# A change to a kernel

A Trainium2 kernel in Tile for eight cores. Each change is traced through the code before it is run; then its result is given, and at the end why.

## The inputs

From the reference program:

~~~python
kernel_name = 'mk_prb_d1_jaxref_r2_17cfbd'
~~~

The reference program's inputs, by name, type and shape, before any split over the cores:

~~~text
L0_attn_x: bfloat16 [4, 2048, 512]
L0_attn_wq: bfloat16 [512, 512]
L0_attn_wk: bfloat16 [512, 512]
L0_attn_wv: bfloat16 [512, 512]
L0_attn_wo: bfloat16 [512, 512]
L0_ffn_Wq: bfloat16 [512, 512]
L0_ffn_bq: bfloat16 [512]
L0_ffn_Wk: bfloat16 [512, 512]
L0_ffn_bk: bfloat16 [512]
L0_ffn_Wv: bfloat16 [512, 512]
L0_ffn_bv: bfloat16 [512]
L0_ffn_Wp: bfloat16 [512, 512]
L0_ffn_bp: bfloat16 [512]
L0_ffn_Wr: bfloat16 [15, 512]
L0_ffn_br: bfloat16 [15]
L0_ffn_Ws: bfloat16 [2, 512]
L0_ffn_bs: bfloat16 [2]
L0_ffn_temperature: bfloat16 [16, 1, 1]
L0_ffn_query_embedding: bfloat16 [16, 1, 32]
~~~

## The kernel

This version passes the check below.

~~~python
import contextlib
import math
from collections import deque
import numpy as np
import concourse.bass as bass
import concourse.tile as tile
from concourse import mybir
from concourse.replica_groups import get_cc_xor_peer_info
F32 = mybir.dt.float32
BF = mybir.dt.bfloat16
AF = mybir.ActivationFunctionType
OP = mybir.AluOpType
AX = mybir.AxisListType
D = 512
HD = 32
NH = 8
HC = NH * HD
T = 2048
NT = T // 128
CH = ("core_a", "core_b")
EPS_ATT = 1e-6
EPS_LN = 1e-5
KB = 1024
EXP_SHIFT = 50.0
DEN_MIN, DEN_MAX = 1e-27, 1e30
def BC(ap, axis, n):
    shape = list(ap.shape)
    shape[axis] = n
    return ap.broadcast_to(shape)
def input_shard_spec():
    spec = {"L0_attn_x": (CH, None, None)}
    for k in ("wq", "wk", "wv"):
        spec["L0_attn_" + k] = (None, "hbm")
    for k in ("Wq", "Wk", "Wv"):
        spec["L0_ffn_" + k] = ("hbm", None)
    for k in ("bq", "bv"):
        spec["L0_ffn_" + k] = ("hbm",)
    for k in ("temperature", "query_embedding"):
        spec["L0_ffn_" + k] = ("hbm", None, None)
    return spec
def kernel(tc, ins, outs):
    nc = tc.nc
    out = outs[0]
    x = ins["L0_attn_x"]
    groups = [list(range(8))]
    pe, dve, act, pool, sp = nc.tensor, nc.vector, nc.scalar, nc.gpsimd, nc.sync
    with contextlib.ExitStack() as es:
        def sb(name, bufs=1):
            return es.enter_context(tc.sbuf_pool(name=name, bufs=bufs))
        const, big, ov = sb("const"), sb("big"), sb("ov")
        wk1, wk2, wk3 = sb("wk1", 1), sb("wk2", 2), sb("wk3", 3)
        pqr, pqn, pp = sb("pqr", 3), sb("pqn", 2), sb("pp", 4)
        pl, pat, pst = sb("pl", 4), sb("pat", 10), sb("pst", 12)
        ps_s = es.enter_context(tc.psum_pool(name="ps_s", bufs=2))
        ps_a = es.enter_context(tc.psum_pool(name="ps_a", bufs=1))
        ps_o = es.enter_context(tc.psum_pool(name="ps_o", bufs=1))
        fixed = contextlib.ExitStack()
        fixed.enter_context(tc.manual_schedule())
        def rowb(src, n):
            return BC(src.rearrange("(o n) -> o n", o=1), 0, 128)
        def ctile(shape, dt, name):
            return const.tile(shape, dt, name=name)
        xq = [ov.tile([128, 4, D], BF, name=f"xq{i}", offset=4 * i * KB) for i in range(4)]
        tmpb = ctile([128, NH], BF, "tmpb")
        qe = ctile([NH, HD], BF, "qe")
        bqb, bvb, bpb = ctile([128, HC], BF, "bqb"), ctile([128, HC], BF, "bvb"), ctile([1, D], BF, "bpb")
        b17 = ctile([128, 17], BF, "b17")
        wrs = ctile([17, D], BF, "wrs")
        wl = {k: big.tile([128, 4, HC], BF, name="l" + k) for k in ("wq", "wk", "wv")}
        wo = big.tile([128, 4, D], BF, name="wo")
        WT = {k: big.tile([128, 4, HC], BF, name="t" + k) for k in ("Wq", "Wk", "Wv")}
        WpT = big.tile([128, 4, D], BF, name="WpT")
        for t in range(4):
            sp.dma_start(out=xq[0][:, t, :], in_=x[0, t * 128:(t + 1) * 128, :])
        def load_x(i):
            sp.dma_start(out=xq[i][:], in_=x[0, i * 512:(i + 1) * 512, :].rearrange("(t p) n -> p t n", p=128))
        for k in ("Wq", "Wk", "Wv"):
            sp.dma_start_transpose(out=WT[k][:], in_=ins["L0_ffn_" + k][:, :])
            if k == "Wk":
                load_x(1)
        act.dma_start(out=tmpb[:], in_=rowb(ins["L0_ffn_temperature"][:, 0, 0], NH))
        act.dma_start(out=qe[:], in_=ins["L0_ffn_query_embedding"][:, 0, :])
        act.dma_start(out=bqb[:], in_=rowb(ins["L0_ffn_bq"][:], HC))
        act.dma_start(out=bvb[:], in_=rowb(ins["L0_ffn_bv"][:], HC))
        load_x(2)
        load_x(3)
        pid = sp.partition_id()
        hf = pid % 2
        halves = (hf * HC, HC - hf * HC)
        for k in ("wv", "wk", "wq"):
            sp.dma_start(out=wl[k][:], in_=ins["L0_attn_" + k].rearrange("(c p) n -> p c n", p=128))
        for j, o in enumerate(halves):
            sp.dma_start_transpose(out=WpT[:, 2 * j:2 * j + 2, :], in_=ins["L0_ffn_Wp"][:, bass.ds(o, HC)])
        def late_loads():
            sp.dma_start(out=bpb[:], in_=ins["L0_ffn_bp"].rearrange("(o n) -> o n", o=1))
            sp.dma_start(out=b17[:, 0:2], in_=rowb(ins["L0_ffn_bs"][:], 2))
            sp.dma_start(out=b17[:, 2:17], in_=rowb(ins["L0_ffn_br"][:], 15))
            for j, o in enumerate(halves):
                sp.dma_start(out=wo[:, 2 * j:2 * j + 2, :],
                             in_=ins["L0_attn_wo"][bass.ds(o, HC), :].rearrange("(c p) n -> p c n", p=128))
                sp.dma_start(out=wrs[0:2, j * HC:(j + 1) * HC], in_=ins["L0_ffn_Ws"][:, bass.ds(o, HC)])
                sp.dma_start(out=wrs[2:17, j * HC:(j + 1) * HC], in_=ins["L0_ffn_Wr"][:, bass.ds(o, HC)])
        xts = {t: xq[t // 4][:, t % 4, :] for t in range(NT)}
        xw = ctile([128, 512], BF, "xw")
        dve.memset(xw[:], 0.0)
        epsb = ctile([128, 2], F32, "epsb")
        dve.memset(epsb[:, 0:1], EPS_LN)
        dve.memset(epsb[:, 1:2], 0.0)
        ident = ctile([128, 128], BF, "ident")
        pool.memset(ident[:], 1.0)
        pool.affine_select(out=ident[:], in_=ident[:], pattern=[[-1, 128]], base=0, channel_multiplier=1,
                           compare_op=OP.is_equal, fill=0.0)
        mhalf = ctile([128, 16], F32, "mhalf")
        pool.memset(mhalf[:], -0.5)
        mone = ctile([128, 4], F32, "mone")
        pool.memset(mone[:], -1.0)
        V = big.tile([128, NT, NH, 33], BF, name="V")
        pool.memset(V[:, :, :, 32:33], 1.0)
        spr = ctile([128, NH], F32, "spr")
        qer = ctile([128, NH], F32, "qer")
        qesp = ctile([128, 2], F32, "qesp")
        spa, spe = ctile([128, NH], F32, "spa"), ctile([128, NH], F32, "spe")
        pool.tensor_scalar(out=spa[:], in0=tmpb[:], scalar1=0.0, scalar2=2.0, op0=OP.min, op1=OP.mult)
        pool.tensor_tensor(out=spa[:], in0=spa[:], in1=tmpb[:], op=OP.subtract)
        act.activation(out=spe[:], in_=spa[:], func=AF.Exp)
        pool.tensor_scalar(out=spe[:], in0=spe[:], scalar1=1.0, scalar2=None, op0=OP.add)
        act.activation(out=spe[:], in_=spe[:], func=AF.Ln)
        act.activation(out=spa[:, 0:1], in_=epsb[:, 1:2], func=AF.Sqrt)
        def softplus():
            pool.tensor_scalar(out=spr[:], in0=tmpb[:], scalar1=0.0, scalar2=None, op0=OP.max)
            pool.tensor_tensor(out=spr[:], in0=spr[:], in1=spe[:], op=OP.add)
            pool.tensor_scalar(out=spr[:], in0=spr[:], scalar1=1.0 / math.sqrt(HD), scalar2=None, op0=OP.mult)
        caus = ctile([128, 128], BF, "caus")
        bmask = ctile([128, 4, 33], BF, "bmask")
        vl = [big.tile([128, 4, NH, 33], BF, name=f"vl{i}") for i in range(2)]
        def late_consts():
            for v in vl:
                pool.memset(v[:, :, :, 32:33], 1.0)
            pool.memset(caus[:], 1.0)
            pool.affine_select(out=caus[:], in_=caus[:], pattern=[[1, 128]], base=0, channel_multiplier=-1,
                               compare_op=OP.is_ge, fill=0.0)
            pool.memset(bmask[:], 0.0)
            for h in range(4):
                pool.memset(bmask[h * 32:(h + 1) * 32, h, :], 1.0)
        xnT = big.tile([128, NT, 4, 128], BF, name="xnT")
        hn = big.tile([128, 2, 8, HC], BF, name="hn")
        ln_o = big.tile([128, 2, 8, HC], BF, name="ln_o")
        den = big.tile([128, NH, NT], F32, name="den")
        KR = [big.tile([128, 4, 512], BF, name=f"KR{g}") for g in range(2)]
        wrsT = ctile([128, 4, 17], BF, "wrsT")
        mv, rst = ctile([128, NT, 2], F32, "mv"), ctile([128, NT], F32, "rst")
        head_mode, rot = [True], [0]
        def psum_o(shape, dt):
            if head_mode[0]:
                rot[0] = (rot[0] + 1) % 3
                if rot[0] < 2:
                    return ps_s.tile(shape, dt, name="S", tag="S")
            return ps_o.tile(shape, dt, name="O", tag="O")
        step = [-1]
        todo = {}
        def after(d, f):
            todo.setdefault(step[0] + d, []).append(f)
        def run_todo(upto):
            while True:
                ks = [k for k in todo if k <= upto]
                if not ks:
                    return
                for f in todo.pop(min(ks)):
                    f()
        def ln_stats(t):
            st = wk3.tile([128, 6], F32, name="bst")
            dve.bn_stats(out=st[:], in_=xts[t])
            dve.bn_aggr(out=mv[:, t, :], in_=st[:])
        def ln_rstd(t0, n):
            pool.tensor_scalar(out=rst[:, t0:t0 + n], in0=mv[:, t0:t0 + n, 1], scalar1=EPS_LN, scalar2=None, op0=OP.add)
            pool.tensor_tensor(out=rst[:, t0:t0 + n], in0=rst[:, t0:t0 + n], in1=mhalf[:, 0:n], op=OP.pow)
        nmr = ctile([128, NT], F32, "nmr")
        def ln_nmr(t0, n):
            pool.tensor_tensor(out=nmr[:, t0:t0 + n], in0=mv[:, t0:t0 + n, 0], in1=rst[:, t0:t0 + n], op=OP.mult)
            pool.tensor_scalar(out=nmr[:, t0:t0 + n], in0=nmr[:, t0:t0 + n], scalar1=-1.0, scalar2=None, op0=OP.mult)
        xn_n = [0]
        def xn_tile():
            xn_n[0] += 1
            return ov.tile([128, 2, D], BF, name="xn", offset=(16 + 2 * (xn_n[0] % 8)) * KB)
        def ln_norm(t, eng, xn):
            if eng is act:
                act.activation(out=xn, in_=xts[t], func=AF.Identity, scale=rst[:, t:t + 1], bias=nmr[:, t:t + 1])
            else:
                eng.tensor_scalar(out=xn, in0=xts[t], scalar1=mv[:, t, 0:1], scalar2=rst[:, t:t + 1],
                                  op0=OP.subtract, op1=OP.mult)
        def ln_pe(t, xns, eng):
            n = len(xns)
            p = psum_o([128, n, 4, 128], BF)
            for i, xn in enumerate(xns):
                for c in range(4):
                    pe.transpose(p[:, i, c, :], xn[:, c * 128:(c + 1) * 128], ident[:])
            if eng is act:
                act.copy(out=xnT[:, t:t + n, :, :], in_=p[:])
            else:
                dve.tensor_copy(out=xnT[:, t:t + n, :, :], in_=p[:])
        def ln_dma(t, n=2, eng=dve):
            xn = xn_tile()
            for i in range(n):
                ln_norm(t + i, eng, xn[:, i, :])
            sp.dma_start_transpose(out=xnT[:, t:t + n, :, :].rearrange("p t c s -> p (t c) s"),
                                   in_=xn[:].rearrange("p t f -> p (t f)"))
        def wrs_T():
            p = psum_o([128, 4, 18], BF)
            for c in range(4):
                pe.transpose(p[:, c, 0:17], wrs[:, c * 128:(c + 1) * 128], ident[0:17, 0:17])
            dve.tensor_copy(out=wrsT[:], in_=p[:, :, 0:17])
        def qe_T():
            p = psum_o([128, NH], BF)
            for r in range(4):
                pe.transpose(p[32 * r:32 * r + 32, :], qe[:], ident[0:NH, 0:NH])
            softplus()
            dve.tensor_tensor(out=qer[:], in0=p[:], in1=spr[:], op=OP.mult)
            for r in range(4):
                pool.tensor_copy(out=qesp[32 * r:32 * r + 32, :],
                                 in_=qer[32 * r:32 * r + 32, :].rearrange("p (g h) -> p g h", h=4)[:, :, r])
        def k_part(n):
            p = psum_o([128, 3, 128], F32)
            for h in range(3):
                for c in range(4):
                    for r in range(4):
                        pe.matmul(p[32 * r:32 * r + 32, h, :], lhsT=WT["Wk"][:, c, 32 * h:32 * h + 32],
                                  rhs=xnT[:, 4 * n + r, c, :],
                                  start=(c == 0), stop=(c == 3))
            dve.tensor_copy(out=KR[0][:, 0:3, n * 128:(n + 1) * 128], in_=p[:])
        def k_round(h):
            p = psum_o([128, 4, 128], F32)
            for c in range(4):
                for r in range(4):
                    pe.matmul(p[32 * r:32 * r + 32, :, :], lhsT=WT["Wk"][:, c, 32 * h:32 * h + 32],
                              rhs=xnT[:, :, c, :].rearrange("p (j r) s -> p r j s", r=4)[:, r],
                              start=(c == 0), stop=(c == 3))
            dve.tensor_copy(out=KR[h // 4][:, h % 4, :], in_=p[:].rearrange("p j s -> p (j s)"))
        ones1 = ctile([1, 128], BF, "ones1")
        dve.memset(ones1[:], 1.0)
        def v_round(n, j, eng=dve):
            p = psum_o([128, 2, NH, 32], F32)
            t0 = 4 * n + 2 * j
            for tt in range(2):
                for c in range(4):
                    pe.matmul(p[:, tt, :, :], lhsT=xnT[:, t0 + tt, c, :],
                              rhs=WT["Wv"][:, c, :], start=(c == 0), stop=(c == 3 and eng is dve))
                if eng is act:
                    pe.matmul(p[:, tt, :, :], lhsT=ones1[:], rhs=bvb[0:1, :], start=False, stop=True)
            if eng is act:
                act.copy(out=V[:, t0:t0 + 2, :, 0:32], in_=p[:])
                return
            dve.tensor_tensor(out=V[:, t0:t0 + 2, :, 0:32], in0=p[:],
                              in1=BC(bvb[:].rearrange("p (o h d) -> p o h d", o=1, d=32), 1, 2), op=OP.add)
        qn, QR = {}, {}
        def q_round(n, t0, nt, h0, nh, fast=False, between=None):
            w = nh * HD
            p = psum_o([128, nt, w], F32)
            for tt in range(nt):
                t = 4 * n + t0 + tt
                for c in range(4):
                    pe.matmul(p[:, tt, :], lhsT=xnT[:, t, c, :],
                              rhs=WT["Wq"][:, c, h0 * HD:h0 * HD + w], start=(c == 0), stop=(c == 3 and not fast))
                if fast:
                    pe.matmul(p[:, tt, :], lhsT=ones1[:], rhs=bqb[0:1, h0 * HD:h0 * HD + w], start=False, stop=True)
            if fast:
                qf = p
            else:
                qf = wk2.tile([128, nt, w], F32, name="qf")
                dve.tensor_tensor(out=qf[:], in0=p[:], in1=BC(bqb[:, h0 * HD:h0 * HD + w].rearrange("p (o n) -> p o n", o=1), 1, nt),
                                  op=OP.add)
            sq = wk1.tile([128, nt * nh, HD], F32, name="sq")
            ss = wk2.tile([128, nt * nh], F32, name="ss")
            f = wk2.tile([128, nt, nh], F32, name="qfac")
            if n not in qn:
                qn[n] = pqn.tile([128, 4, HC], BF, name="qn")
            e = dve if fast else pool
            q3 = qf[:].rearrange("p t (h d) -> p (t h) d", d=HD)
            if fast:
                act.activation(out=sq[:], in_=q3, func=AF.Square)
            else:
                dve.tensor_tensor(out=sq[:], in0=q3, in1=q3, op=OP.mult)
            dve.tensor_reduce(out=ss[:], in_=sq[:], axis=AX.X, op=OP.add)
            if fast:
                act.activation(out=ss[:], in_=ss[:], func=AF.Sqrt, bias=epsb[:, 1:2])
                between()
                dve.reciprocal(out=ss[:], in_=ss[:])
            else:
                pool.tensor_tensor(out=ss[:], in0=ss[:], in1=mhalf[:, 0:nt * nh], op=OP.pow)
            e.tensor_tensor(out=f[:], in0=ss[:].rearrange("p (t h) -> p t h", t=nt),
                            in1=BC(spr[:, h0:h0 + nh].rearrange("p (o h) -> p o h", o=1), 1, nt), op=OP.mult)
            e.tensor_tensor(out=qn[n][:, t0:t0 + nt, h0 * HD:h0 * HD + w].rearrange("p t (h d) -> p t h d", d=HD),
                            in0=qf[:].rearrange("p t (h d) -> p t h d", d=HD),
                            in1=BC(f[:].rearrange("p t (h o) -> p t h o", o=1), 3, HD), op=OP.mult)
        def qr_round(h, eng=dve):
            p = psum_o([128, 4, 128], BF)
            for t in range(4):
                for r in range(4):
                    pe.transpose(p[32 * r:32 * r + 32, t, :], qn[0][:, t, 32 * h:32 * h + 32], ident[:])
            if (0, 0) not in QR:
                QR[0, 0] = pqr.tile([128, 4, 512], BF, name="QR")
            d = QR[0, 0][:, h, :].rearrange("p (t n) -> p t n", t=4)
            if eng is act:
                act.activation(out=d, in_=p[:], func=AF.Identity, bias=qer[:, h:h + 1])
            else:
                dve.tensor_scalar(out=d, in0=p[:], scalar1=qer[:, h:h + 1], scalar2=None, op0=OP.add)
        qd_n = [0]
        def qt_round(g, n):
            p = psum_o([128, 4, 128], BF)
            for t in range(4):
                pe.transpose(p[:, t, :], qn[n][:, t, g * 128:(g + 1) * 128], ident[:])
            qt = wk2.tile([128, 512], BF, name="QT")
            dve.tensor_scalar(out=qt[:].rearrange("p (t n) -> p t n", t=4), in0=p[:],
                              scalar1=qesp[:, g:g + 1], scalar2=None, op0=OP.add)
            QR[g, n] = pqr.tile([128, 4, 512], BF, name="QR")
            qd_n[0] += 1
            qd = nc.dram_tensor(f"qd{qd_n[0]}", [128, 512], BF)
            sp.dma_start(out=qd[:, :], in_=qt[:])
            for r in range(4):
                sp.dma_start(out=QR[g, n][32 * r:32 * r + 32, :, :], in_=qd[:, :].rearrange("(h d) s -> d h s", h=4))
        banks, blocks = [], []
        def block(h, q0, ql, fin=None, acc_of=None, a0=0):
            blocks.append((h, q0, ql, fin, acc_of, a0))
            return len(blocks) - 1
        def key_tiles(ql, j0, j1):
            per = 512 // ql
            return [[4 * (j + i) + r for i in range(per)] for j in range(j0, j1, per) for r in range(4)]
        ids = [block(h, 0, 512, None, 0, 4 * h) for h in range(3)]
        for j in range(4):
            for h in range(3):
                for kts in key_tiles(512, j, j + 1):
                    banks.append((ids[h], kts, kts[0] == 0, kts[0] == 15))
        order = [(h, 0, 512) for h in range(3, NH)]
        for q0, ql in ((512, 512), (1024, 512), (1536, 256), (1792, 256)):
            order += [(h, q0, ql) for h in range(NH)]
        for (h, q0, ql) in order:
            bid = block(h, q0, ql, (q0 // 256, ql // 256) if h == NH - 1 else None)
            lst = key_tiles(ql, 0, 4)
            for i, kts in enumerate(lst):
                banks.append((bid, kts, i == 0, i == len(lst) - 1))
        steps = [banks[i:i + 3] for i in range(0, len(banks), 3)]
        ns = len(steps)
        first_use = {}
        for i, st in enumerate(steps):
            for (bid, *_) in st:
                first_use.setdefault((blocks[bid][0], blocks[bid][1] // 512), i)
        S, P = {}, {}
        acc = {}
        ajobs = {r: deque() for r in range(4)}
        credit = [0]
        AT, a_done, live = {}, {}, [0]
        owed = [0]
        WARM = 1600
        def emit_qk(i):
            S[i] = ps_s.tile([128, 3, 512], F32, name="S", tag="S")
            while owed[0] > 0:
                pe.matmul(S[i][:, 0, :], lhsT=xw[:, 0:128], rhs=xw[:], start=True, stop=True)
                owed[0] -= 512
            rows = set()
            for s, (bid, kts, first, last) in enumerate(steps[i]):
                h, q0, ql = blocks[bid][:3]
                for m, kt in enumerate(kts):
                    r, j = kt % 4, kt // 4
                    rows.add(r)
                    pe.matmul(S[i][:, s, m * ql:(m + 1) * ql],
                              lhsT=KR[h // 4][32 * r:32 * r + 32, h % 4, j * 128:(j + 1) * 128],
                              rhs=QR[h // 4, q0 // 512][32 * r:32 * r + 32, h % 4, q0 % 512:q0 % 512 + ql], start=True, stop=True)
            if len(rows) == 3:
                r = ({0, 1, 2, 3} - rows).pop()
                if ajobs[r] and live[0] < 10 and allow_a():
                    return a_round(*ajobs[r].popleft())
            return None
        def a_round(h, n):
            g, r = h // 4, h % 4
            p = psum_o([128, 4, 128], F32)
            for c in range(4):
                pe.matmul(p[:, c, :], lhsT=lT["wk", g, n][32 * r:32 * r + 32, c * 128:(c + 1) * 128],
                          rhs=lT["wq", g, n][32 * r:32 * r + 32, c * 128:(c + 1) * 128], start=True, stop=True)
            live[0] += 1
            def evac():
                AT[h, n] = pat.tile([128, 4, 128], BF, name="AT")
                dve.tensor_tensor(out=AT[h, n][:], in0=p[:], in1=BC(caus[:].rearrange("p (o t) -> p o t", o=1), 1, 4),
                                  op=OP.mult)
                a_done[n] = a_done.get(n, 0) + 1
            return evac
        def emit_exp(i):
            n = len(steps[i])
            P[i] = pp.tile([128, 3, 512], BF, name="P")
            act.activation(out=P[i][:, 0:n, :], in_=S[i][:, 0:n, :], func=AF.Exp, bias=-EXP_SHIFT)
        fin_q = []
        def pv_parts(i):
            lst = list(enumerate(steps[i]))
            for s, (bid, kts, first, last) in lst[:-1]:
                if last and blocks[bid][4] in (None, 0) and lst[s + 1][1][2] and blocks[lst[s + 1][1][0]][4] is None:
                    return lst[:s + 1], lst[s + 1:]
            return lst, []
        def emit_pv(i, part):
            for s, (bid, kts, first, last) in part:
                h, q0, ql, fin, acc_of, a0 = blocks[bid]
                nq = ql // 128
                if first:
                    if acc_of is None:
                        acc[bid] = ps_a.tile([128, nq * 33], F32, name="A", tag="A")
                    elif acc_of == bid:
                        acc[bid] = ps_a.tile([128, 396], F32, name="A", tag="A")
                    else:
                        acc[bid] = acc[acc_of]
                a = acc[bid][:, a0 * 33:(a0 + nq) * 33].rearrange("p (t e) -> p t e", e=33)
                opens = acc_of is None or acc_of == bid
                for m, kt in enumerate(kts):
                    for qt in range(nq):
                        pe.matmul(a[:, qt, :], lhsT=P[i][:, s, m * ql + qt * 128:m * ql + (qt + 1) * 128],
                                  rhs=V[:, kt, h, :], start=(opens and first and m == 0 and qt == 0),
                                  stop=(last and m == len(kts) - 1), skip_group_check=True)
                if last:
                    t0 = q0 // 128
                    sm = wk3.tile([128, nq, 33], F32, name="sm")
                    dve.tensor_copy(out=sm[:], in_=a)
                    rd = den[:, h, t0:t0 + nq]
                    pool.tensor_scalar(out=rd, in0=sm[:, :, 32], scalar1=1e-37, scalar2=None, op0=OP.max)
                    rc = wk2.tile([128, nq], F32, name="rc")
                    pool.tensor_tensor(out=rc[:], in0=rd, in1=mone[:, 0:nq], op=OP.pow)
                    pool.tensor_tensor(
                        out=hn[:, :, t0 // 2:(t0 + nq) // 2, h * 32:(h + 1) * 32].rearrange("p s m d -> p m s d"),
                        in0=sm[:, :, 0:32].rearrange("p (m s) d -> p m s d", s=2),
                        in1=BC(rc[:].rearrange("p (m s o) -> p m s o", s=2, o=1), 3, 32), op=OP.mult)
                    if fin is not None:
                        fin_q.append(fin)
        lT, l_ok, kna, St = {}, set(), {}, {}
        def lp_round(which, g, n):
            d = lT[which, g, n] = pl.tile([128, 512], BF, name="l" + which)
            p = psum_o([128, 512], F32)
            for c in range(4):
                pe.matmul(p[:], lhsT=wl[which][:, c, g * 128:(g + 1) * 128], rhs=xnT[:, 4 * n:4 * n + 4, c, :],
                          start=(c == 0), stop=(c == 3))
            xs = wk2.tile([128, 512], BF, name="lxs")
            dve.tensor_copy(out=xs[:], in_=p[:])
            e = wk2.tile([128, 512], BF, name="lxe")
            def f1():
                act.activation(out=e[:], in_=xs[:], func=AF.Exp)
            def f2():
                dve.tensor_scalar(out=e[:], in0=e[:], scalar1=1.0, scalar2=None, op0=OP.min)
                dve.scalar_tensor_tensor(out=d[:], in0=xs[:], scalar=1.0, in1=e[:], op0=OP.add, op1=OP.max)
                l_ok.add((which, g, n))
                if which == "wq":
                    for h in range(4 * g, 4 * g + 4):
                        ajobs[h % 4].append((h, n))
            after(1, f1)
            after(2, f2)
        def lv_round(n, j):
            p = psum_o([128, 2, HC], F32)
            for tt in range(2):
                t = 4 * n + 2 * j + tt
                for c in range(4):
                    pe.matmul(p[:, tt, :], lhsT=xnT[:, t, c, :], rhs=wl["wv"][:, c, :],
                              start=(c == 0), stop=(c == 3))
            dve.tensor_copy(out=vl[n % 2][:, 2 * j:2 * j + 2, :, 0:32], in_=p[:].rearrange("p t (h d) -> p t h d", d=32))
        def kn_round(n):
            p = psum_o([128, 2, 4, 128], BF)
            for g in range(2):
                for c in range(4):
                    pe.transpose(p[:, g, c, :], lT["wk", g, n][:, c * 128:(c + 1) * 128], ident[:])
            kna[n] = wk1.tile([128, 2, 4, 128], BF, name="kna")
            dve.tensor_copy(out=kna[n][:], in_=p[:])
        bm = bmask[:].rearrange("p h e -> p (h e)")
        def delta_round(gcs):
            k = len(gcs)
            p = psum_o([128, k, 132], F32)
            for i, (g, c) in enumerate(gcs):
                pe.matmul(p[:, i, :], lhsT=kna[c // 4][:, g, c % 4, :], rhs=vl[(c // 4) % 2][:, c % 4, 4 * g:4 * g + 4, :],
                          start=True, stop=True)
            dl = wk2.tile([128, k, 132], F32, name="dl")
            dve.tensor_copy(out=dl[:], in_=p[:])
            for i, (g, c) in enumerate(gcs):
                if c == 0:
                    run = dl[:, i, :]
                else:
                    run = wk3.tile([128, 132], F32, name=f"srun{g}")[:]
                    pool.tensor_tensor(out=run, in0=dl[:, i, :], in1=St["run", g], op=OP.add)
                St["run", g] = run
                s = St[c + 1, g] = pst.tile([128, 132], BF, name="st")
                pool.tensor_tensor(out=s[:], in0=run, in1=bm, op=OP.mult)
        def o_round(c):
            n = c // 4
            p = psum_o([128, NH, 33], F32)
            for g in range(2):
                if c > 0:
                    pe.matmul(p[:, 4 * g:4 * g + 4, :], lhsT=lT["wq", g, n][:, (c % 4) * 128:(c % 4 + 1) * 128],
                              rhs=St[c, g][:], start=(g == 0), stop=False, skip_group_check=True)
                for h in range(4 * g, 4 * g + 4):
                    pe.matmul(p[:, h, :], lhsT=AT[h, n][:, c % 4, :], rhs=vl[n % 2][:, c % 4, h, :],
                              start=(c == 0 and h == 0), stop=True, skip_group_check=True)
            live[0] -= NH if c % 4 == 3 else 0
            d = wk2.tile([128, NH], F32, name="lden")
            dve.tensor_scalar(out=d[:], in0=p[:, :, 32], scalar1=EPS_ATT, scalar2=None, op0=OP.add)
            dve.reciprocal(out=d[:], in_=d[:])
            dve.tensor_tensor(out=ln_o[:, c % 2, c // 2, :].rearrange("p (h d) -> p h d", d=32), in0=p[:, :, 0:32],
                              in1=BC(d[:].rearrange("p (h o) -> p h o", o=1), 2, 32), op=OP.mult)
        def xchg(src, m0, n, name):
            own = wk2.tile([128, 2, HC], BF, name="xo")[:, 0:n]
            peer = wk2.tile([128, 2, HC], BF, name="xp")[:, 0:n]
            with tc.collective(replica_groups=groups, shared_outs=[peer], sems=2) as cc:
                passed = cc.remote_sem_update_broadcast(cc.sems[1]).ins
                for arm in tc.SwitchCoreId([mybir.EngineType.Pool], n=128):
                    to = get_cc_xor_peer_info(arm.logical, 1)
                    cc.remote_dma(peer, src[:, 1 - arm.logical % 2, m0:m0 + n, :], remote_sem=cc.sems[0],
                                  pid=to.peer_pid, routing_id=to.peer_routing_id, dma_engine_mask=to.peer_dma_mask)
                cc.wait_inc(cc.sems[0], 16, acquire=[peer])
                cc.wait_inc(cc.sems[1], passed.remote_sem_inc(), acquire=[peer])
            sp.dma_start(out=own, in_=src[:, bass.ds(hf, 1), m0:m0 + n, :].rearrange("p o m d -> p (o m) d"))
            return own, peer
        def toT(parts, n, name):
            p = psum_o([128, n, 4, 128], BF)
            for i in range(n):
                for c in range(4):
                    pe.transpose(p[:, i, c, :], parts[c // 2][:, i, (c % 2) * 128:(c % 2 + 1) * 128], ident[:])
            d = wk2.tile([128, 2, 4, 128], BF, name=name)[:, 0:n]
            dve.tensor_copy(out=d[:], in_=p[:])
            return d
        xd = x[0].rearrange("(m s p) f -> s p m f", s=2, p=128)
        rr, rr_ok = {}, set()
        def lin_out(n):
            box = {}
            def go():
                box["p"] = xchg(ln_o, 2 * n, 2, "lx")
                box["x"] = wk1.tile([128, 2, D], BF, name="xr")
                sp.dma_start(out=box["x"][:], in_=xd[bass.ds(hf, 1), :, 2 * n:2 * n + 2, :].rearrange("s p m f -> p (s m) f"))
            def tr():
                box["T"] = toT(box["p"], 2, "hT")
                rr[n] = wk2.tile([128, 2, D], F32, name="rr")
            def mm(i):
                p = psum_o([128, 512], F32)
                for c in range(4):
                    pe.matmul(p[:], lhsT=box["T"][:, i, c, :], rhs=wo[:, c, :], start=(c == 0), stop=False)
                pe.matmul(p[:], lhsT=ones1[:], rhs=bpb[:], start=False, stop=True)
                dve.tensor_tensor(out=rr[n][:, i, :], in0=p[:], in1=box["x"][:, i, :], op=OP.add)
                if i:
                    rr_ok.add(n)
            return [(go, 0, 0), (tr, 550, 4), (lambda: mm(0), 1050, 2), (lambda: mm(1), 1050, 0)]
        every_n = [0]
        def finish(m0, n, last=False):
            box = {}
            G = wk2.tile([128, 2], F32, name="G")
            def go():
                box["p"] = xchg(hn, m0, n, "hx")
            def tr():
                box["T"] = toT(box["p"], n, "hT")
            def logits():
                p = psum_o([128, n, 17], F32)
                for i in range(n):
                    for c in range(4):
                        pe.matmul(p[:, i, :], lhsT=box["T"][:, i, c, :], rhs=wrsT[:, c, :], start=(c == 0), stop=(c == 3))
                l = wk2.tile([128, n, 17], F32, name="lg")
                dve.tensor_tensor(out=l[:], in0=p[:], in1=BC(b17[:].rearrange("p (o e) -> p o e", o=1), 1, n), op=OP.add)
                m = wk2.tile([128, n, 2], F32, name="lm")
                dve.tensor_reduce(out=m[:, :, 0], in_=l[:, :, 0:2], axis=AX.X, op=OP.max)
                dve.tensor_reduce(out=m[:, :, 1], in_=l[:, :, 2:17], axis=AX.X, op=OP.max)
                dve.tensor_tensor(out=l[:, :, 0:2], in0=l[:, :, 0:2], in1=BC(m[:, :, 0:1], 2, 2), op=OP.subtract)
                dve.tensor_tensor(out=l[:, :, 2:17], in0=l[:, :, 2:17], in1=BC(m[:, :, 1:2], 2, 15), op=OP.subtract)
                e = wk2.tile([128, n, 17], F32, name="le")
                after(1, lambda: act.activation(out=e[:], in_=l[:], func=AF.Exp))
                def gates():
                    z = wk2.tile([128, n, 4], F32, name="lz")
                    t8 = wk2.tile([128, n, 8], F32, name="t8")
                    for i in range(n):
                        dve.max(out=t8[:, i, :], in_=e[:, i, 2:17])
                    dve.tensor_reduce(out=z[:, :, 0], in_=e[:, :, 0:2], axis=AX.X, op=OP.add)
                    dve.tensor_reduce(out=z[:, :, 1], in_=e[:, :, 2:17], axis=AX.X, op=OP.add)
                    dve.tensor_reduce(out=z[:, :, 2], in_=t8[:, :, 0:3], axis=AX.X, op=OP.add)
                    dve.reciprocal(out=z[:, :, 0:2], in_=z[:, :, 0:2])
                    sw = wk2.tile([128, n, 2], F32, name="sw")
                    dve.tensor_tensor(out=sw[:], in0=e[:, :, 0:2], in1=BC(z[:, :, 0:1], 2, 2), op=OP.mult)
                    u = wk2.tile([128, n, 2], F32, name="lu")
                    dve.tensor_tensor(out=u[:, :, 0], in0=sw[:, :, 0], in1=sw[:, :, 1], op=OP.add)
                    dve.scalar_tensor_tensor(out=u[:, :, 1], in0=z[:, :, 2], scalar=3.0, in1=z[:, :, 1], op0=OP.mult, op1=OP.mult)
                    dve.tensor_tensor(out=u[:], in0=u[:], in1=sw[:], op=OP.mult)
                    dve.tensor_reduce(out=G[:, 0:n], in_=u[:], axis=AX.X, op=OP.add)
                    dve.tensor_scalar(out=G[:, 0:n], in0=G[:, 0:n], scalar1=2.0, scalar2=None, op0=OP.mult)
                after(2, gates)
            mine = wk2.tile([128, 2, D], BF, name="mine")[:, 0:n]
            def wp(i):
                p = psum_o([128, 512], F32)
                for c in range(4):
                    pe.matmul(p[:], lhsT=box["T"][:, i, c, :], rhs=WpT[:, c, :], start=(c == 0), stop=(c == 3))
                dve.scalar_tensor_tensor(out=mine[:, i, :], in0=p[:], scalar=G[:, i:i + 1],
                                         in1=rr[m0 // 2][:, (m0 + i) % 2, :], op0=OP.mult, op1=OP.add)
            def send():
                ev = ov.tile([128, 8, n, D], BF, name="every", offset=16 * KB * (every_n[0] % 2))
                every_n[0] += 1
                with tc.collective(replica_groups=groups, shared_outs=[ev[:]], sems=1) as cc:
                    inc = cc.remote_dma_broadcast_einops(
                        ev[:].rearrange("p r t f -> p r (t f)"), mine.rearrange("p t f -> p (t f)"),
                        remote_sem=cc.sems[0], repeat="R p f -> S p R f")
                    cc.wait_inc(cc.sems[0], inc, acquire=[ev[:]])
                def store():
                  for i in range(n):
                    for b in range(4):
                        sp.dma_start(out=out[b, (m0 + i) * 256:(m0 + i + 1) * 256, :].rearrange("(s p) f -> p s f", p=128),
                                     in_=ev[:, 2 * b:2 * b + 2, i, :])
                after(6, store)
            items = [(go, 0, 0), (tr, 270 * n, 4), (logits, 200 * n, 1)]
            if last:
                items.insert(1, (flag_send, 0, 0))
            items += [(lambda i=i: wp(i), 1050, 3 if i == 0 else 0) for i in range(n)]
            items.append((send, 0, 0))
            return items
        flag, flags = ctile([128, 1], BF, "flag"), ctile([128, 8, 1], BF, "flags")
        nbad = ctile([128, 1], mybir.dt.int32, "nbad")
        ones2 = ctile([128, 128], BF, "ones2")
        pool.memset(ones2[:], 1.0)
        def flag_make():
            ok = wk1.tile([128, NH, NT], F32, name="ok")
            dve.tensor_scalar(out=ok[:], in0=den[:], scalar1=DEN_MIN, scalar2=None, op0=OP.is_ge)
            dve.scalar_tensor_tensor(out=ok[:], in0=den[:], scalar=DEN_MAX, in1=ok[:], op0=OP.is_le, op1=OP.mult)
            o1 = wk1.tile([128, 1], F32, name="ok1")
            dve.tensor_reduce(out=o1[:], in_=ok[:], axis=AX.XY, op=OP.min)
            bad = wk1.tile([128, 1], BF, name="bad")
            dve.tensor_scalar(out=bad[:], in0=o1[:], scalar1=-1.0, scalar2=1.0, op0=OP.mult, op1=OP.add)
            p = ps_a.tile([128, 1], F32, name="A", tag="A")
            pe.matmul(p[:], lhsT=ones2[:], rhs=bad[:], start=True, stop=True)
            dve.tensor_copy(out=flag[:], in_=p[:])
        def flag_send():
            with tc.collective(replica_groups=groups, shared_outs=[flags[:]], sems=1) as cc:
                inc = cc.remote_dma_broadcast_einops(flags[:], flag[:], remote_sem=cc.sems[0], repeat="R p f -> S p R f")
                cc.wait_inc(cc.sems[0], inc, acquire=[flags[:]])
        def flag_sum():
            dve.tensor_reduce(out=nbad[:], in_=flags[:, :, 0], axis=AX.X, op=OP.max)
        def shifted():
            qn.clear()
            for n in range(4):
                for j in range(2):
                    q_round(n, 2 * j, 2, 0, NH)
                for g in range(2):
                    qt_round(g, n)
                for tq in range(4):
                    t = 4 * n + tq
                    for h in range(NH):
                        sc = [ps_s.tile([128, 3, 512], F32, name="S", tag="S") for _ in range(2)]
                        m = wk2.tile([128, 2], F32, name="smx")
                        pb = [pp.tile([128, 3, 512], BF, name="P") for _ in range(2)]
                        for k in range(2):
                            for i in range(2):
                                r = 2 * k + i
                                pe.matmul(sc[k][:, i, :],
                                          lhsT=QR[h // 4, n][32 * r:32 * r + 32, h % 4, tq * 128:(tq + 1) * 128],
                                          rhs=KR[h // 4][32 * r:32 * r + 32, h % 4, :], start=True, stop=True)
                            dve.tensor_reduce(out=m[:, k:k + 1], in_=sc[k][:, 0:2, :], axis=AX.XY, op=OP.max)
                        dve.tensor_scalar(out=m[:, 0:1], in0=m[:, 0:1], scalar1=m[:, 1:2], scalar2=-1.0,
                                          op0=OP.max, op1=OP.mult)
                        a = ps_a.tile([128, 33], F32, name="A", tag="A")
                        for k in range(2):
                            act.activation(out=pb[k][:, 0:2, :], in_=sc[k][:, 0:2, :], func=AF.Exp, bias=m[:, 0:1])
                            p = ps_o.tile([128, 8, 128], BF, name="O", tag="O")
                            for i in range(8):
                                pe.transpose(p[:, i, :], pb[k][:, i // 4, i % 4 * 128:(i % 4 + 1) * 128], ident[:])
                            pt = pp.tile([128, 3, 512], BF, name="P")[:, 0:2, :].rearrange("p a (j s) -> p (a j) s", s=128)
                            dve.tensor_copy(out=pt, in_=p[:])
                            for i in range(8):
                                pe.matmul(a[:], lhsT=pt[:, i, :], rhs=V[:, 4 * (i % 4) + 2 * k + i // 4, h, :],
                                          start=(k == 0 and i == 0), stop=(k == 1 and i == 7))
                        rd = wk2.tile([128, 1], F32, name="srd")
                        dve.reciprocal(out=rd[:], in_=a[:, 32:33])
                        dve.tensor_scalar(out=hn[:, t % 2, t // 2, h * 32:(h + 1) * 32], in0=a[:, 0:32],
                                          scalar1=rd[:], scalar2=None, op0=OP.mult)
            for n in range(4):
                for _, f, *_ in [(0, *it) for it in lin_out(n) + finish(2 * n, 2)]:
                    f()
                    step[0] += 1
                    run_todo(10 ** 6)
        def keep_warm(n):
            warm = ps_o.tile([128, 512], F32, name="O", tag="O")
            for i in range(n):
                pe.matmul(warm[:], lhsT=xw[:, 0:128], rhs=xw[:], start=True, stop=True)
        keep_warm(14)
        xn = [xn_tile(), xn_tile()]
        for t in range(4):
            ln_stats(t)
            if t % 2:
                ln_rstd(t - 1, 2)
        for j in range(2):
            for i in range(2):
                ln_norm(2 * j + i, dve, xn[j][:, i, :])
            ln_pe(2 * j, [xn[j][:, 0, :], xn[j][:, 1, :]], dve if j else act)
        qe_T()
        for t in range(4, 8):
            ln_stats(t)
            if t % 2:
                ln_rstd(t - 1, 2)
                if t == 5:
                    ln_nmr(4, 2)
        def meanwhile():
            k_part(0)
            ln_dma(4, 2, act)
            act.activation(out=nmr[:, 15:16], in_=epsb[:, 1:2], func=AF.Exp)
        q_round(0, 0, 4, 0, 4, True, meanwhile)
        ln_dma(6)
        v_round(0, 0)
        qr_round(0)
        qr_round(1)
        qr_round(2, act)
        for t in range(8, 12):
            ln_stats(t)
            if t % 2:
                ln_rstd(t - 1, 2)
        head_mode[0] = False
        early = {
            0: [lambda: ln_dma(8), lambda: v_round(0, 1), lambda: ln_dma(10)],
            1: [lambda: k_part(1)],
            2: [lambda: v_round(1, 0)] + [lambda t=t: ln_stats(t) for t in (12, 13)] + [lambda: ln_rstd(12, 2), lambda: ln_dma(12)],
            3: [lambda: v_round(1, 1)] + [lambda t=t: ln_stats(t) for t in (14, 15)] + [lambda: ln_rstd(14, 2), lambda: ln_dma(14), late_consts],
            4: [lambda: k_part(2)],
            5: [lambda: v_round(2, 0), late_loads],
            6: [lambda: v_round(2, 1)],
            8: [lambda: k_part(3)],
            7: [lambda: q_round(0, 0, 4, 4, 4)],
            9: [lambda: v_round(3, 0)],
            10: [lambda: v_round(3, 1)],
        }
        crit = []
        def need(dl, cost, f, *a):
            crit.append((dl, len(crit), cost, lambda: f(*a)))
        need(first_use[3, 0] - 4, 1050, k_round, 3)
        need(first_use[3, 0] - 3, 600, qr_round, 3)
        for n in range(4):
            for g in range(2):
                if n == 0 and g == 0:
                    continue
                dl = first_use[4 * g, n]
                if n and g == 0:
                    for j in range(2):
                        need(dl - 21 + 2 * j, 1050, q_round, n, 2 * j, 2, 0, NH)
                need(dl - (10 if n else 7), 300, qt_round, g, n)
        for h in range(4, NH):
            need(first_use[h, 0] - 3, 1050, k_round, h)
        crit = deque(sorted(crit))
        chain, proj, lout = deque(), deque(), deque()
        def push(q, items, ready=None):
            for j, (f, cost, d) in enumerate(items):
                q.append((ready if j == 0 else None, f, cost, d))
        def lin_proj(n):
            it = [(lambda j=j: lv_round(n, j), 1050, 0) for j in range(2)]
            for k in ("wk", "wq"):
                it += [(lambda k=k, g=g: lp_round(k, g, n), 1050, 1 if g else 0) for g in range(2)]
            return it
        def lin_state(n):
            return [(lambda: kn_round(n), 550, 0)] + [(lambda x=x: delta_round([(g, 4 * n + c) for g, c in x]), 250, 0) for x in (
                [(0, 0), (0, 1), (0, 2)], [(1, 0), (1, 1), (1, 2)], [(0, 3), (1, 3)])]
        def lin_o(n):
            return [(lambda c=c: o_round(c), 400, 0) for c in range(4 * n, 4 * n + 4)]
        def all_l(n):
            return lambda: all((k, g, n) in l_ok for k in ("wk", "wq") for g in range(2))
        o_done = set()
        push(chain, [(wrs_T, 150, 0)])
        for n in range(4):
            push(proj, lin_proj(n), None if n < 2 else (lambda n=n: n - 2 in o_done))
            push(chain, lin_state(n), all_l(n))
            push(chain, lin_o(n) + [(lambda n=n: o_done.add(n), 0, 0)], lambda n=n: a_done.get(n, 0) == NH)
            push(lout, lin_out(n), lambda n=n: n in o_done)
        fins = deque()
        last = {id(q): [0] for q in (fins, chain, proj, lout)}
        def ready(q, i):
            return q and i >= last[id(q)][0] + q[0][3] and (q[0][0] is None or q[0][0]())
        def take(q, i):
            _, f, cost, _ = q.popleft()
            last[id(q)][0] = i
            return f, cost
        def choose(i, test):
            if ready(fins, i) and test(fins[0][2]):
                return fins
            if crit and crit[0][0] <= i + (10 if crit[0][2] > 500 else 4) and test(crit[0][2]):
                return crit
            late = [lout] if fins and fins[0][0] is not None and not fins[0][0]() else []
            for q in late + [chain, proj, lout]:
                if ready(q, i) and test(q[0][2]):
                    return q
            return None
        def allow_a():
            i = step[0]
            if crit and crit[0][0] <= i:
                return False
            return FLOOR < credit[0] and not (credit[0] >= BIG and choose(i, lambda c: c > 500) is not None)
        RATE, CAP, BIG = 560, 1100, 500
        FLOOR = -400
        held = []
        emit_qk(0)
        for i in range(ns):
            step[0] = i
            emit_exp(i)
            run_todo(i)
            used = None
            if i + 1 < ns:
                used = emit_qk(i + 1)
            if i > 0:
                emit_pv(i - 2, held)
                now, held = pv_parts(i - 1)
                emit_pv(i - 1, now)
            if used:
                used()
            while fin_q:
                m0, n = fin_q.pop(0)
                fins.extend((None if j else (lambda m0=m0: m0 // 2 in rr_ok), f, c, d)
                            for j, (f, c, d) in enumerate(finish(m0, n)))
            for f in early.get(i, ()):
                f()
            if i == 0:
                fixed.close()
                fixed.enter_context(tc.manual_schedule(engines={mybir.EngineType.SP}))
            if i == 11:
                fixed.close()
            if i < 11:
                continue
            done = []
            if used:
                credit[0] -= 430
                done.append(128)
            while crit and crit[0][0] <= i:
                _, _, cost, f = crit.popleft()
                f()
                credit[0] -= cost
                done.append(1.95 * cost if cost > 500 else cost)
            while True:
                q = choose(i, lambda c: c == 0)
                if q is None:
                    break
                take(q, i)[0]()
            if not used and credit[0] > FLOOR and not done:
                big = lambda c: c > 500
                small = lambda c: c <= 500
                q = choose(i, big) if credit[0] >= BIG else None
                if q is None:
                    q = choose(i, small)
                if q is crit:
                    _, _, cost, f = crit.popleft()
                elif q is not None:
                    f, cost = take(q, i)
                if q is not None:
                    f()
                    credit[0] -= cost
                    done.append(1.95 * cost if cost > 500 else cost)
            print('ST', i, credit[0], 'A' if used else '-', done, 'L', live[0], 'aj', sum(map(len, ajobs.values())), 'ch', len(chain), 'pr', len(proj), 'fi', len(fins), 'cr', len(crit), 'lo', len(lout))
            credit[0] = min(credit[0] + RATE, CAP)
            given = sum(c for c in done)
            owed[0] = max(owed[0] + WARM - 760 - int(given), -700)
        emit_pv(ns - 2, held)
        emit_pv(ns - 1, list(enumerate(steps[ns - 1])))
        flag_make()
        while fin_q:
            m0, n = fin_q.pop(0)
            fins.extend((None, f, c, d) for (f, c, d) in finish(m0, n, True))
        head_mode[0] = True
        run_todo(10 ** 6)
        for q in (proj, chain, lout, fins):
            while q:
                step[0] += 1
                while any(ajobs.values()):
                    for r in range(4):
                        if ajobs[r]:
                            a_round(*ajobs[r].popleft())()
                q.popleft()[1]()
                run_todo(10 ** 6)
        flag_sum()
        head_mode[0] = False
        with tc.If(nc.values_load(nbad[0:1, 0:1]) > 0):
            shifted()
~~~

## The check

Each version is built for the chip and then run in the instruction-level simulator with its race detector on. The run must end, and the outputs must be finite and agree with the reference within bounds. A version can fail by a data race, a semaphore race, a deadlock, NaN or inf, wrong values, a read of memory that it has not written, or a refusal by the build. The simulator fills memory that was never written with NaN and refuses most reads of bytes that still belong to an earlier tile. Tile gives a tile its slot at its first write; tiles of one tag take their slots in the order in which the code first writes them, while other ready work may be reordered; a deadlock over slots is found when the kernel is built.

## Change 1, to the kernel above

~~~diff
--- before.py
+++ after.py
@@ -778,7 +778,7 @@
             if crit and crit[0][0] <= i:
                 return False
             return FLOOR < credit[0] and not (credit[0] >= BIG and choose(i, lambda c: c > 500) is not None)
-        RATE, CAP, BIG = 560, 1100, 500
+        RATE, CAP, BIG = 620, 1100, 500
         FLOOR = -400
         held = []
         emit_qk(0)
~~~

### Trace

1. The diff has one hunk: `RATE, CAP, BIG = 560, 1100, 500` becomes 620. RATE is a Python number read only in `credit[0] = min(credit[0] + RATE, CAP)`. No shape, bank, semaphore or index changes. What moves is the step at which `crit`, `chain`, `proj`, `lout`, `fins` and the A rounds are emitted, and hence the first-write order across tags "O", "QR", "lwk"/"lwq", "AT", "st", "hT", "xp" and "rr".

2. Scale. Steps 0..10 hit `if i < 11: continue`, so they are unchanged. There are 512 banks, so `ns` is 171. Work per n is 6300 (proj) + 1300 + 1600 (chain) + 3440 (A) + 2650 (lout) = 15290, or 61160 in all. `crit` adds about 14250 and three two-tile finishes 9120, plus 1520. That is about 86000, against 160 steps x 560 = 89600 before and 99200 now. Work ends earlier, so less is left for the tail.

3. Does an earlier `qt_round` take a QR slot (3 bufs) still being read? `choose` admits small `crit` items only from deadline - 4. First uses (4g, n): 21, 42, 64, 85, 106, 128, 138. QR[1,1] comes from step 50 and reuses QR[0,0], last read at bank 63, step 21. QR[0,2] comes from 71, and QR[1,0] ends at step 42. QR[1,2] comes from 92, and QR[0,1] ends at 63. QR[0,3] comes from 114, and QR[1,1] ends at 85. QR[1,3] comes from 124, and QR[0,2] ends at 106. The window does not depend on RATE.

4. `qn` has 2 bufs. q_round(2) can start at 64 - 10 = 54, and qn[0]'s last reader is qt_round(1,0), forced by step 14. q_round(3) starts from 97, with qt_round(1,1) forced by 54. `k_round` for 3..7 is forced three or four steps before use by `while crit and crit[0][0] <= i`.

5. "lwk"/"lwq" have 4 slots each, two per n. Could lp_round for n=2 precede the readers of n=0? `push(proj, ..., lambda n=n: n - 2 in o_done)` gates it, and `o_done.add` follows the last `o_round`. The same gate covers `vl[n % 2]`. "st" has 12: two carried plus eight new make 10. `kna` has one slot, but chain order finishes delta rounds before the next `kn_round`.

6. lxs/lxe have 2 bufs, with f1 and f2 at +1 and +2. Can three lp rounds overlap? Credit at the cap: 1100 - 1050 + 620 = 670 permits a second one; then 670 - 1050 + 620 = 240 < BIG. Even a third would follow `run_todo(i)`, which runs the first f2.

7. "AT" has 10 slots. Could one row starve so that ten live tiles leave an n incomplete, with the tail then overrunning the slots? Row r is free every fourth step. With 620, an A nets +190 and a big item -430, so a big item falls about every 3.3 steps: credit 640 -> big -> 210 -> A 400 -> A 590 -> big. The skipped step drifts against period four. Jobs of n+1 need six further 1050-cost items, about 18 steps, giving each row about four chances for its two jobs. Starvation is not indicated, although `crit` items perturb the pattern and no gate excludes it.

8. "rr" has 2 slots, and rr[n] needs finish(2(n-2))'s `wp` emitted first. If lin_out(n) came earlier, its O tile (one buffer) would wait on a later reader, a slot deadlock. Can more credit cause that? finish(0) arrives near step 44 and goes first in `choose`; while it waits, `late` favours lout(0). By then at most 33 x 620 = 20460 is spent, far short of three linear groups, so rr[2] is later. finish(2) arrives near 87 and ends near 100 to 105. Everything before lin_out(3) is about 73000, so step 129 at best. The order holds with over 20 steps of slack.

9. "hT", "xo" and "xp" have 2 bufs. lout and fins are each sequential, one live set per queue. "xr" has one and lives go..mm(1). "every" alternates offsets; sends 0 and 2 are over 40 steps apart, while `after(6, store)` emits the store sooner. All cores run the same order, so collectives stay matched.

10. `owed` only adds warm matmuls into S, overwritten with `start=True`.

11. Weighing: nothing fails on the traced schedule. The riskiest items are rr[3], closed by the step count against finish(2), and AT balance, held by `live[0] < 10` and the long gap between groups. The forecast is a pass; the residual risk is a slot deadlock.

Verdict before the run: it passes the check (chance of passing: 86 in 100).

### Result

The version deadlocked.

~~~text
concourse.bass_interp.DeadlockException: Deadlock detected!
Tile xr_6077 (needed by I-6078, InstDMACopy from kernel.py::526) is waiting for a slot of tag 'xr' (without tag= or offset=, a tile's tag is its name) of pool 'wk1' (bufs=1); all of that tag's slots are held by xr_5912.
Tile O_5094 (needed by I-5095, InstMatmult from kernel.py::376) is waiting for a slot of tag 'O' (without tag= or offset=, a tile's tag is its name) of pool 'ps_o' (bufs=1); all of that tag's slots are held by O_5073.
Tile AT_5071 (needed by I-5072, InstTensorTensor from kernel.py::381) is waiting for a slot of tag 'AT' (without tag= or offset=, a tile's tag is its name) of pool 'pat' (bufs=10); all of that tag's slots are held by AT_1777, AT_1801, AT_1836, AT_1919, AT_1947, AT_2008, AT_2105, AT_2195, AT_2250, AT_2276.
Tile S_5087 (needed by I-5088, InstMatmult from kernel.py::376) is waiting for a slot of tag 'S' (without tag= or offset=, a tile's tag is its name) of pool 'ps_s' (bufs=2); all of that tag's slots are held by S_5066, S_5080.
If the tiles on a line above must be live at the same time, raise bufs= for their tag or give some of them another tag.
Core 0, ins I-5079, InstTensorTensor from kernel.py::381 deadlocked waiting for instruction I-5072, InstTensorTensor from kernel.py::381 to start in instruction I-5079
Core 0, ins I-5086, InstTensorTensor from kernel.py::381 deadlocked waiting for instruction I-5079, InstTensorTensor from kernel.py::381 to start in instruction I-5086
Core 0, ins I-5089, InstMatmult from kernel.py::376 deadlocked waiting for instruction I-5088, InstMatmult from kernel.py::376 to start in instruction I-5089
Core 0, ins I-5090, InstMatmult from kernel.py::376 deadlocked waiting for instruction I-5088, InstMatmult from kernel.py::376 to start in instruction I-5090
Core 0, ins I-5093, InstTensorTensor from kernel.py::381 deadlocked waiting for instruction I-5088, InstMatmult from kernel.py::376 to complete in instruction I-5093
[cut]
~~~

## Trying a fix

Step 7 named this risk, an "AT" row that starves, and dismissed it. Recounted, row 2 misses `(6, 0)` at step 52, so AT_1777 to AT_2276 are likely seven tiles of n=0 and three of n=1. `live[0] < 10` then bars the eighth, and AT_5071 waits in the tail. A slot must stay reserved for each missing tile of group n-1.

~~~diff
--- before.py
+++ after.py
@@ -367,5 +367,5 @@
             if len(rows) == 3:
                 r = ({0, 1, 2, 3} - rows).pop()
-                if ajobs[r] and live[0] < 10 and allow_a():
+                if ajobs[r] and live[0] + NH - a_done.get(ajobs[r][0][1] - 1, NH) < 10 and allow_a():
                     return a_round(*ajobs[r].popleft())
             return None
~~~

A tile of group n is now admitted only if slots remain for all missing tiles of n-1, so at most two run ahead and `o_round` can always follow. Recounted with RATE at 620, `(6, 0)` enters at step 56, `o_done` gains 0 near 63 and 1 near 94. About 36000 of work then faces 47000 of credit. The remaining risk is a later delay that leaves two groups for the tail, or a changed order over "rr"; both look unlikely. Chance of passing: 84 in 100.

The patched version passed the check.

The run confirms that the patched order builds and passes the check; it was not run on a chip. The reservation cures the stall, keeps RATE at 620 and gives up A rounds that ran over two tiles ahead. "`o_round` can always follow" holds only inside the step loop: the final `while any(ajobs.values())` drain tests neither `live` nor the reserve and is the other place to mend. The messages shown give no step numbers, although the code's `print('ST', i, ...)` would; those above come from stepping the printed code.

## Why change 1 failed

The rule, from the message and the code: a slot's release must not lie behind the instruction that waits for the slot. An `o_round` releases tiles only once `a_done.get(n, 0) == NH`, so a full pool must hold one complete group. Nothing enforced that before the change. At 560 the credit order protected these lines: stepping the printed code, group 0's eighth A round came at step 49, before group 1 could fill the pool. Stepped in the same way at 620, the pool is full after step 54 with seven tiles of group 0 and three of group 1. The final drain then emits all pending A rounds before the first `o_round`, so AT_5071 waits for a slot that only a later `o_round` frees.

On a chip. The build stops while the instructions are being ordered, so no program exists and nothing reaches a chip.

The trace in hindsight. Step 7 asked the right question, whether a starved row could leave an incomplete group and overrun the tail, then closed it on averages: "about four chances". After group 0's last `lp_round` only five 1050-cost items, not six, precede group 1's first jobs, and between steps 37 and 51 row 2 is free three times and used once. The last step took `live[0] < 10` as protection, yet a cap on the total keeps no room for the missing tile of group 0. Once ten tiles are live it bars that tile, and without the cap the tile's first write would wait for a slot all the same. The patched version makes the limit depend on the group. The scheduler is deterministic Python, so running `credit`, the free row and `ajobs` step by step would have settled it.

Step 5 leaned on the `o_done` gate, but the tail's `q.popleft()[1]()` never tests it. Step 8's budget assumed that the linear branch keeps moving; once `o_done` stalls, that timing fails, and with it step 9's forty steps between sends. Step 2 counted total work and missed that credit cannot buy a blocked item.

Recounted, 512 banks, 171 steps, 15290 per group and 14250 for `crit` are right. The trace named no second fault, only a residual slot deadlock, and the passing run showed none behind the first.

To carry over. When a pacing constant changes in a build-time scheduler with a live-tile cap, run the job queues by hand and check that the cap cannot fill with parts of two groups. Then check whether the final drain still obeys the cap and the readiness gates.
